# A change to a kernel

A Trainium2 kernel in raw Bass for eight cores. Each change is traced through the code before it is run; then its result is given, and at the end why.

## The inputs

The reference program's inputs, by name, type and shape, before any split over the cores:

~~~text
L0_attn_a_x: float32 [4, 512, 256]
L0_attn_a_qkv_w: float32 [16, 48]
L0_attn_a_conv_w0: float32 [8, 1, 3, 3]
L0_attn_a_conv_b0: float32 [8]
L0_attn_a_conv_w1: float32 [8, 1, 3, 3]
L0_attn_a_conv_b1: float32 [8]
L0_attn_a_proj_w: float32 [16, 16]
L0_attn_a_proj_b: float32 [16]
L0_attn_a_ln_w: float32 [16]
L0_attn_a_ln_b: float32 [16]
L0_attn_b_w_qkv: float32 [768, 256]
L0_attn_b_b_qkv: float32 [768]
L0_ffn_gate_W_packed: int32 [2048, 128]
L0_ffn_gate_scales: float32 [2048, 8]
L0_ffn_up_W_packed: int32 [2048, 128]
L0_ffn_up_scales: float32 [2048, 8]
L0_ffn_down_W_packed: int32 [256, 1024]
L0_ffn_down_scales: float32 [256, 64]
~~~

## The kernel

This version passes the check below. Parts that the changes do not touch are left out, as marked.

~~~python
from collections import namedtuple
from contextlib import ExitStack
import numpy as np
import concourse.bass as bass
from concourse import mybir
P = 128
CORES = 8
PAIR = 2
ROWS, D = 512, 256
RT = ROWS // P
OWN = ROWS // PAIR
QT = OWN // P
GRP = 32
OGRP = GRP // PAIR
KT = D // P
CH = 16
HCH = CH // 2
WIN = 8
HALVES = D // (WIN * CH)
WG = RT * HALVES
BLK = WIN * HCH
F = 2048
NCH = F // P
QB = 32
NH, HD = 16, 16
HG = P // HD
OW = 2 * HD + 1
CHUNK = 6
PR = 3
EPS = 1e-5
ROOT_BITS, ROOT_LINE, ROOT_CUBE, ROOT_LAST = 0x5F202000, 1.6808161, 0.70257502, 0.375
NEG = -1e30
X_EXP = 11
W_EXP = 12
I_EXP = -8
WB_EXP = 6
MAX_EXP = 8
MQK, MKQ = 2 * P, P // PAIR
C_ID = 0
C_MQK = C_ID + P
C_MKQ = C_MQK + MQK
C_COS = C_MKQ + MKQ
C_SIN = C_COS + ROWS
C_ALL = C_SIN + ROWS
QK_STRIP = {1: (0, 512), 0: (512, 256)}
KQ_STRIP = {3: (0, 64), 0: (64, 256), 1: (320, 192), 2: (512, 128)}
STRIPS = 640
PAD = MKQ
SIDE = PAD + STRIPS // 2
KEYS_OF = ({0: (0, P), 1: (1, 0)}, {0: (0, 2 * P), 1: (1, P), 2: (1, 2 * P), 3: (0, 0)})
PICKED = 4
MATRICES = ("gate", "up", "down")
QUARTERS = 4
PIECE = F // QUARTERS
PIECES = ((0, 0), (1, 0), (2, 0), (0, 1), (1, 1), (2, 1), (0, 2), (1, 2), (2, 2), (0, 3), (1, 3), (2, 3))
READY = {piece: n + 1 for n, piece in enumerate(PIECES)}
EARLY = 3
SIGNALS = """
# ... lines 59 to 72 left out
LASTING = """
x_taken x_rows_in attn_b_weights_in a_back0 a_back1 codes_in0 codes_in1 codes_in2 codes_decoded weight_f32_ready weight_hi_ready weight_lo_ready x_out_stored
""".split() + [f"scales_in{n}" for n in range(len(PIECES))]
ROW_SIGNALS = "var_ready rstd_ready xn_ready xt_ready xt_evacuated xt_lo_ready dve_chain".split()
FEED_SIGNALS = ROW_SIGNALS + """
# ... lines 78 to 80 left out
def program(nc, x, x_rows, a_qkv_blocks, a_shifted_blocks, a_proj_blocks, a_taps, a_conv_bias, a_proj_w, a_rows,
# ... lines 82 to 85 left out
    ALU = mybir.AluOpType
    ACT = mybir.ActivationFunctionType
    AX = mybir.AxisListType
    ctx = ExitStack()
    with ctx:
        def sb(name, shape, dt=f32):
            return ctx.enter_context(nc.sbuf_tensor(name, shape, dt))
        s = {}
        for name in SIGNALS + LASTING:
            s[name] = ctx.enter_context(nc.semaphore(name))
        shared = s
        def signals_of(stage, names):
            own = {name: ctx.enter_context(nc.semaphore(f"{name}_{stage}")) for name in names}
            return {**shared, **own}
# ... lines 100 to 104 left out
        cos_t = con[:, C_COS:C_COS + ROWS]
        sin_t = con[:, C_SIN:C_SIN + ROWS]
# ... lines 107 to 121 left out
        wb_hi = sb("wb_hi", [P, KT, 5, NH * HD], f16)
        wb_lo = sb("wb_lo", [P, KT, 5, NH * HD], f16)
# ... lines 124 to 143 left out
        xh, xl = (row_memory[:, (6 + n) * ROWS:(7 + n) * ROWS].bitcast(f16).rearrange("p (k r) -> p k r", k=KT)
                  for n in range(2))
# ... lines 146 to 149 left out
        PRODUCTS = 2 * WG * WIN * WIN * HCH
        CODES_AT = PRODUCTS
        QKV_AT = CODES_AT + 3 * F + 3 * F // 4
        TEMPS_AT = QKV_AT + 2 * F
# ... lines 154 to 169 left out
        banks = ctx.enter_context(nc.psum_tensor("banks", [P, 8, 512], f32))
        def bank(i, n=1):
            return banks[:, i:i + n, :].rearrange("p a b -> p (a b)")
        def chain(eng, sem):
            count = [0]
            def link(ins):
                count[0] += 1
                ins.then_inc(sem, 1)
                eng.wait_ge(sem, count[0])
            return link
        def ln_gather(s, dve, link, tiles):
            for j in tiles:
                ins = nc.vector.bn_aggr(mv[:, j, :], stats[:, j, :])
            link(ins)
            here = slice(tiles[0], tiles[-1] + 1)
            nc.vector.tensor_scalar(veps[:, here], mv[:, here, 1], EPS, 2.0 ** (-2 * X_EXP), ALU.add, ALU.mult
                                    ).then_inc(s["var_ready"], 1)
        def end_stats(dve, link, n):
            for j in range(n * QT, (n + 1) * QT):
                dve.wait_ge(first_feed["f_done"], j + 1)
                ins = nc.vector.bn_stats(stats[:, j, :], X[:, j, :])
            link(ins)
            ln_gather(second_rows, dve, link, range(n * QT, (n + 1) * QT))
        def ln_root(s, pool, tiles, n=0):
            pool.wait_ge(s["var_ready"], n + 1)
            here = slice(tiles[0], tiles[-1] + 1)
            nc.gpsimd.tensor_tensor(rstd[:, here], veps[:, here], half_neg[:, here], ALU.pow).then_inc(s["rstd_ready"], 1)
        def ln_apply(s, dve, src, tiles, n=0):
            dve.wait_ge(s["rstd_ready"], n + 1)
            for j in tiles:
                nc.vector.tensor_scalar(xn[:, j, :], src[:, j, :], mv[:, j, 0:1], rstd[:, j:j + 1],
                                        ALU.subtract, ALU.mult).then_inc(s["xn_ready"], 1)
        def keep_clock(o, count):
            for _ in range(count):
                nc.tensor.matmul(o, w_hi[0][:, F - P:F], w_hi[0][:, F - ROWS:F], start=True, stop=True)
        def turned_bank(n, kt):
            return bank((6, 4)[n] + kt)
        def transpose_rows(s, pe, columns, tiles, n=0):
            for j in tiles:
                pe.wait_ge(s["xn_ready"], j + 1)
                for kt in range(KT):
                    ins = nc.tensor.transpose(turned_bank(n, kt)[:, j * P:(j + 1) * P], columns(xn[:, j, :], kt), ident)
            ins.then_inc(s["xt_ready"], 1)
# ... lines 213 to 228 left out
        R = 3
# ... lines 230 to 233 left out
        LAG = 2
# ... lines 235 to 253 left out
        def wb_piece(w, n):
            return w.rearrange("p k n -> p (k n)")[:, n * D * KT:(n + 1) * D * KT]
        wb_parts = [w[:].rearrange("p k w n -> p k (w n)") for w in (wb_hi, wb_lo)]
        def window_view(t, br, which=None):
            v = t[:, :, which, :] if which is not None else t.rearrange("p a b c -> p a (b c)")
            v = v.rearrange("p a (b c) -> p a b c", c=HCH)
            return v if br == 0 else v.rearrange("p a b c -> p b a c")
        def by_channel(br, g):
            if br:
                return tuple(qk_cols[:, w, g] for w in range(2))
            return tuple(qkv_rows[:, g, w, :].rearrange("p (c t) -> p c t", t=WIN) for w in range(2))
        def by_token(br, which):
            if br:
                return v_cols[:, :, which, :].rearrange("p a (t c) -> p t a c", c=HCH)
            return qkv_rows[:, :, 2 + which, :].rearrange("p g (t c) -> p g t c", c=HCH)
        BYTE_LOW = 0x0F0F0F0F
        FLOAT_BITS = -0x71FF7200
# ... lines 271 to 283 left out
        def decode_values(dve, n):
            m, c2 = PIECES[n]
            dve.wait_ge(s["codes_decoded"], n + 1)
            dve.wait_ge(s[f"scales_in{n}"], 16)
            if n >= 2:
                dve.wait_ge(s["weight_lo_ready"], n - 1)
            g = scale[m][:, c2 * PIECE:(c2 + 1) * PIECE].unsqueeze(1).broadcast_to([P, 2, PIECE])
            nc.vector.scalar_tensor_tensor(wf[n % 2][:].rearrange("p (e n) -> p e n", e=2), mag[n % 2][:],
                                           rpow2[:, m:m + 1], g, ALU.mult, ALU.mult
                                           ).then_inc(s["weight_f32_ready"], 1)
        def piece_of(w, n):
            m, c2 = PIECES[n]
            if m < 2:
                return w[m][:].rearrange("p (k f) -> p k f", k=KT)[:, :, c2 * PIECE:(c2 + 1) * PIECE]
            return w[m][:, 2 * c2 * PIECE:2 * (c2 + 1) * PIECE].rearrange("p (c e h) -> p e c h", e=2, h=D)
        def values_of(n):
            o = wf[n % 2][:].rearrange("p (e n) -> p e n", e=2)
            return o if PIECES[n][0] < 2 else o.rearrange("p e (c h) -> p e c h", h=D)
        def weight_hi(act, n):
            act.wait_ge(s["weight_f32_ready"], n + 1)
            nc.scalar.activation(piece_of(w_hi, n), values_of(n), ACT.Copy).then_inc(s["weight_hi_ready"], 1)
        def weight_lo(dve, n):
            dve.wait_ge(s["weight_hi_ready"], n + 1)
            nc.vector.tensor_tensor(piece_of(w_lo, n), values_of(n), piece_of(w_hi, n), ALU.subtract
                                    ).then_inc(s["weight_lo_ready"], 1)
        LATE_AT = dict(zip((0, 1, 3, 4, 5, 7, 8, 9, 11), range(EARLY, len(PIECES))))
        WB_AT, WB_PIECES = NCH - 6, 5
        HALVED = {0: (0, 1, 2, 3), 3: (1, 2, 3)}
        def halved_by(stage, n):
            return sum(len(HALVED.get(t, ())) for t in range(stage)) + HALVED[stage].index(n) + 1
        def halve(dve, stage):
            for n in HALVED[stage]:
                dve.wait_ge(s["a_product"], WG * stage + 2 * n + 2)
                lower, upper = (prod[stage % 2][:, x * HCH // 2:(x + 1) * HCH // 2, 2 * n:2 * n + 2].rearrange(
                    "p c g b -> p c (g b)") for x in range(2))
                nc.vector.tensor_tensor(lower, lower, upper, ALU.add).then_inc(s["a_halved"], 1)
# ... lines 320 to 339 left out
        def second_half(t, f, m):
            return t[BLK:].rearrange("p f (i a r) -> p f a i r", a=WIN, r=4)[:, f, 4 * m:4 * m + 4]
        def second_turned(f, m):
            return bank(6 + m)[BLK:].rearrange("p (a f i r) -> p f a i r", f=2, i=16, r=4)[:, f]
        def add_attention(dve, n):
            dve.wait_ge(s["x_rows_in"], 16)
            dve.wait_ge(s[f"a_back{n}"], 16 * QT)
            for j in range(n * QT, (n + 1) * QT):
                nc.vector.tensor_tensor(X[:, j], X[:, j], a_back[:, j], ALU.add).then_inc(s["x_taken"], 1)
        def prepare():
            def sync(sp):
                def load_scale(n):
                    m, c2 = PIECES[n]
                    cols = slice(c2 * PIECE, (c2 + 1) * PIECE)
                    sc = (gate_scale_t, up_scale_t, down_scale_t)[m]
                    sp.dma_start(scale[m][:, cols], sc[:, cols].unsqueeze(1).broadcast_to(
                        [D // QB, QB // 2, PIECE])).then_inc(s[f"scales_in{n}"], 16)
                def attn_a(dst, src):
                    sp.dma_start(dst, src).then_inc(s["attn_a_weights_in"], 16)
                for j in range(RT):
                    sp.dma_start(X[:, j], x[0, j * P:(j + 1) * P]).then_inc(s[f"a_x_in{j}"], 16)
# ... lines 361 to 383 left out
                for j in range(RT):
                    dst = scratch[:, j * P * CH:(j + 1) * P * CH].rearrange("c (p w) -> p c w", w=CH)
                    sp.wait_ge(s["a_tok_ready"], j + 1)
                    sp.dma_start(dst, t4[:, j]).then_inc(s[f"a_stored{j // QT}"], 16)
                for o in range(PAIR):
                    sp.wait_ge(s[f"a_stored{o}"], 16 * QT)
                    for t in range(QT):
                        sp.dma_start(a_back[:, QT * o + t],
                                     back[t * CH // QT:(t + 1) * CH // QT, o * OGRP:(o + 1) * OGRP]
                                     ).then_inc(s[f"a_back{o}"], 16)
            def gpsimd(pool):
                nc.gpsimd.memset(half_neg[:], -0.5).then_inc(s["constants_set"], 1)
                nc.gpsimd.memset(zeros[:], 0.0).then_inc(s["constants_set"], 1)
                nc.gpsimd.memset(ones[:], 1.0).then_inc(s["constants_set"], 1)
                nc.gpsimd.memset(two_rows[:], 0.0).then_inc(s["constants_set"], 1)
                pool.wait_ge(s["constants_set"], 4)
                for n in (0, GRP):
                    nc.gpsimd.memset(two_rows[n:n + 1], 1.0).then_inc(s["constants_set"], 1)
                pool.wait_ge(s["constants_set"], 6)
                for n in range(2):
                    pool.wait_ge(s["a_var_ready"], n + 1)
                    here = slice(n * QT, (n + 1) * QT)
                    nc.gpsimd.tensor_tensor(a_rstd[:, here], a_veps[:, here], half_neg[:, here], ALU.pow
                                            ).then_inc(s["a_rstd_ready"], 1)
                pool.wait_ge(s["weight_f32_ready"], 1)
                pool.wait_ge(s["attn_a_weights_in"], 16 * 5)
                xt3 = xna[:].rearrange("p j (t c) -> p (j t) c", c=CH)
                nc.gpsimd.tensor_tensor(xt3, xt3, lb.unsqueeze(1).broadcast_to([P, RT * CH, CH]), ALU.add
                                        ).then_inc(s["a_xn_biased"], 1)
# ... lines 413 to 574 left out
            def vector(dve):
                link = chain(dve, s["dve_chain_a"])
                nc.vector.memset(w_hi[0][:, F - ROWS:F], 0.0).then_inc(s["clock_words_set"], 1)
                def taps_of(br, tap):
                    return conv[:, br, tap, :].unsqueeze(1).broadcast_to([P, WIN, HCH])
# ... lines 580 to 610 left out
                def scale_max_own():
                    dve.wait_ge(s["scale_max_turned"], 1)
                    link(nc.vector.tensor_reduce(smax_own[:], bank(4)[0:3, 0:P], AX.X, ALU.max))
                    nc.vector.tensor_scalar(smax_diag[:], ident[0:3, 0:3], smax_own[:, 0:1], None, ALU.mult
                                            ).then_inc(s["scale_max_spread"], 1)
                def take_projected():
                    dve.wait_ge(s["conv_bias_projected"], 1)
                    nc.vector.tensor_tensor(pb_, pb_, bank(5)[:, 0:CH], ALU.add).then_inc(s["conv_bias_taken"], 1)
                    dve.wait_ge(s["scale_max_all"], 1)
                    nc.vector.tensor_scalar(gmax[:], bank(4)[:, P:P + 3], 1e-30, None, ALU.max
                                            ).then_inc(s["scale_max_taken"], 1)
                def centre_projection():
# ... lines 623 to 631 left out
                    for n, row in enumerate((pb_, pb_w[:])):
                        link(nc.vector.tensor_copy(bias_parts[:, n], row))
                        nc.vector.tensor_tensor(bias_parts[GRP:GRP + 1, n], row[GRP:GRP + 1], bias_parts[GRP:GRP + 1, n],
                                                ALU.subtract).then_inc(s["a_bias_ready"], 1)
                def scale_powers():
                    dve.wait_ge(s["scale_max_taken"], 1)
                    link(nc.vector.tensor_scalar(pow2[:].bitcast(i32), gmax[:].bitcast(i32), 0x7F800000, None,
                                                 ALU.bitwise_and))
                    link(nc.vector.reciprocal(rpow2[:], pow2[:]))
                    link(nc.vector.tensor_scalar(rpow2[:], rpow2[:], 2.0 ** (W_EXP + 14), None, ALU.mult))
                def softmax(br):
                    s64 = score[br][:].rearrange("p g i j -> p (g i) j")
                    S = bank(br).rearrange("p (w j) -> p w j", j=WIN)
                    dve.wait_ge(s["a_summed"], 4 * (br + 1))
                    link(nc.vector.tensor_reduce(smx[br][:], S, AX.X, ALU.max))
                    nc.vector.tensor_tensor(s64, S, smx[br][:].unsqueeze(2).broadcast_to([P, WG * WIN, WIN]),
                                            ALU.subtract).then_inc(s["a_score_shifted"], 1)
                def probabilities(br):
                    s64 = score[br][:].rearrange("p g i j -> p (g i) j")
                    r = rsum[br][:].rearrange("p g i -> p (g i)")
                    dve.wait_ge(s["a_exp_ready"], br + 1)
                    link(nc.vector.tensor_reduce(r, s64, AX.X, ALU.add))
                    link(nc.vector.reciprocal(r, r))
                    nc.vector.tensor_tensor(s64, s64, r.unsqueeze(2).broadcast_to([P, WG * WIN, WIN]), ALU.mult
                                            ).then_inc(s["a_prob_ready"], 1)
                    dve.wait_ge(s["a_prob_ready"], br + 1)
# ... lines 658 to 679 left out
                TH = RT * CH // 2
                full = [P, TH, CH]
                def half_of(t, m):
                    return t[:, m * RT * D // 2:(m + 1) * RT * D // 2].rearrange("p (t c) -> p t c", c=CH)
# ... lines 684 to 726 left out
        def gate_bank(i):
            return bank((0, 1, 6)[i % 3])
        def up_bank(i):
            return bank((2, 3, 7)[i % 3])
        def feed_forward(last):
# ... lines 732 to 735 left out
            G = ROWS // rows
            NST = NCH // G
            per_bank = tiles // 2
            def down_tile(j):
                return bank(4 + j // per_bank)[:, j % per_bank * D:(j % per_bank + 1) * D]
            def sync(sp):
                if not last:
                    sp.wait_ge(s["a_summed"], 16)
                    sp.dma_start(wb32, b_qkv_t.rearrange("(k p) w n -> p k (w n)", p=P)
                                 ).then_inc(s["b_weights_f32_in"], 16)
                if last:
                    sp.wait_ge(s["f_done"], tiles)
                    sp.dma_start(out.rearrange("(j p) w -> p j w", p=P), xn[:, 0:tiles]
                                 ).then_inc(s["x_out_stored"], 16)
                    sp.wait_ge(s["x_out_stored"], 16)
            def gpsimd(pool):
                for n, these in enumerate(parts):
                    ln_root(s, pool, these, n)
            def scalar(act):
# ... lines 755 to 757 left out
                for n, these in enumerate(parts):
                    act.wait_ge(s["xt_ready"], n + 1)
                    cols = slice(these[0] * P, (these[-1] + 1) * P)
                    for kt in range(KT):
                        nc.scalar.copy(xh[:, kt, cols], turned_bank(n, kt)[:, cols]).then_inc(s["xt_evacuated"], 1)
                def gelu(i):
                    act.wait_ge(s["gate_ready"], i + 1)
                    if i >= 2:
                        act.wait_ge(s["inter_ready"], i - 1)
                    nc.scalar.activation(gl[i % 2], gate_bank(i), ACT.Gelu_apprx_tanh, scale=c_ge[:, 0:1]
                                         ).then_inc(s["gelu_ready"], 1)
                def inter_hi(i):
                    act.wait_ge(s["inter_ready"], i + 1)
                    if i >= R:
                        act.wait_ge(s["down_used"], i - R + 1)
                    nc.scalar.copy(ih[i % R], inter[i % R]).then_inc(s["inter_hi_ready"], 1)
# ... lines 774 to 785 left out
            def tensor(pe):
# ... lines 787 to 792 left out
                def even_and_odd(r, kt):
                    return r.rearrange("p (m k) -> p k m", k=KT)[:, kt]
                transpose_rows(s, pe, even_and_odd, parts[0])
                keep_clock(bank(0), 1)
                def hidden(m, i, o, part=None):
                    cols = slice(0, rows) if part is None else slice(part[0] * P, (part[-1] + 1) * P)
                    for g in range(G):
# ... lines 800 to 856 left out
            def vector(dve):
                link = chain(dve, s["dve_chain"])
                def row_stats(these):
                    for j in these:
                        dve.wait_ge(s["x_taken"], j + 1)
                        ins = nc.vector.bn_stats(stats[:, j, :], X[:, j, :])
                    link(ins)
                def low_parts(n):
                    cols = slice(parts[n][0] * P, (parts[n][-1] + 1) * P)
                    for kt in range(KT):
                        dve.wait_ge(s["xt_evacuated"], KT * n + kt + 1)
                        nc.vector.tensor_tensor(xl[:, kt, cols], turned_bank(n, kt)[:, cols], xh[:, kt, cols],
                                                ALU.subtract).then_inc(s["xt_lo_ready"], 1)
                if last:
                    ln_gather(s, dve, link, parts[0])
# ... lines 872 to 888 left out
                def inter_lo(i):
                    dve.wait_ge(s["inter_hi_ready"], i + 1)
                    if i >= R:
                        dve.wait_ge(s["down_used"], i - R + 1)
                    nc.vector.tensor_tensor(il[i % R], inter[i % R], ih[i % R], ALU.subtract
                                            ).then_inc(s["inter_lo_ready"], 1)
# ... lines 895 to 916 left out
                def rows_end(j):
                    dve.wait_ge(s["down_finished"], j // per_bank + 1)
                    nc.vector.scalar_tensor_tensor((xn if last else X)[:, j], down_tile(j), c_dn[:, 0:1], X[:, j],
                                                   ALU.mult, ALU.add).then_inc(s["f_done"], 1)
# ... lines 921 to 929 left out
        va = part([P, RT, NH, OW + 1], f16)
        qf = part([P, 4, ROWS])
        rsin = part([P, 4, ROWS])
        rh = part([P, 4, ROWS], f16)
        rl = part([P, 4, ROWS], f16)
        def turn_bank(t, swap):
            if t == 3:
                return bank(5)[:, swap * OWN:(swap + 1) * OWN]
            return bank((0, 2, 6)[t] + swap)
        def turn_of(t):
            return t // 2, (0, 1, 1, 0)[t]
        def wide(which):
            return ROWS if which else OWN
        def by_core(v):
            return v.rearrange("p (o c k) -> p o c k", o=PAIR, k=OGRP)
        def in_order(v):
            return v.rearrange("p (c o k) -> p o c k", o=PAIR, k=OGRP)
        def own_rows(v):
            return v.rearrange("p (c o k) -> p o c k", o=PAIR, k=OGRP)[:, 0]
        vf = part([P, RT, NH, HD])
        pt = [part([P, 2, STRIPS // 2]) for _ in range(PR)]
        padded = part([P, 2 * PR, 2, SIDE], f16)
        ph_w, pl_w = ([padded[:, x * PR + n] for n in range(PR)] for x in range(2))
        ph, pl = ([w[:, :, PAD:] for w in ws] for ws in (ph_w, pl_w))
        nmax = sb("nmax", [P, NH * QT])
        mxh = sb("mxh", [2 * QT, 2, 2, P], f16)
        rec = sb("rec", [P, QT, CHUNK])
        osc = sb("osc", [P, QT, CHUNK, HD])
        ring = 2
        steps = NH + 2
        AHEAD = 5
        PAIRED = 4
        SHARED = 3
        halves = [range(QT), range(QT, RT)]
        PICK_ORDER = ((0, 0), (1, 0), (1, 1), (1, 2), (1, 3), (0, 2))
        def pick_bank(which, n):
            return bank(n) if which else bank(4 + n // 2)
        def max_bank(q):
            return bank(2) if q else bank(4)
        def score_base(n):
            return ring * (n % 2) if n < PAIRED else 0
        def out_bank(c):
            return bank((6, 7, 3)[c])[:, 0:QT * CHUNK * OW].rearrange("p (j n c) -> p j n c", j=QT, c=OW)
        def column_bank():
            return bank(4, 2)
        def attention_b():
            s = second_rows
            def sync(sp):
                sp.wait_ge(first_feed["down_finished"], 2)
                sp.dma_start(ks[64:67], ring_rows[0:3]).then_inc(s["b_max_row_in"], 16)
                sp.dma_start(qs[64:65], ring_rows[3:4, :, 0:OWN]).then_inc(s["b_max_row_in"], 16)
                def spill_out(t):
                    g, which = turn_of(t)
                    first = (PICKED, HG)[g]
                    rows = slice(HD * first % P, P)
                    for lo, src, ready in ((0, rh, "b_hi_ready"), (1, rl, "b_lo_ready")):
                        sp.wait_ge(s[ready], t + 1)
                        sp.dma_start(spill[which, first:HG * (g + 1), lo, :, 0:wide(which)],
                                     src[rows, t, 0:wide(which)]).then_inc(s[f"b_spilled{t}"], 16)
                def stack(t):
# ... lines 990 to 994 left out
                    dst = (qs, ks)[which]
                    sp.dma_start(dst[0:2 * HD, heads, :], both).then_inc(stacked, 16)
                    if which:
                        sp.dma_start(dst[2 * HD:4 * HD, heads, :], both).then_inc(stacked, 16)
                    else:
                        for c, lo in ((2, 1), (3, 0)):
# ... lines 1001 to 1007 left out
                def max_row(q):
                    max_in = s[f"b_max_in{q % 2}"]
                    if q >= 2:
                        sp.wait_ge(max_in, 32 * (q // 2))
                    for lo in range(2):
                        sp.wait_ge(s["b_max_lo"] if lo else s["b_max_hi"], q + 1)
                        sp.dma_start(qs[65 + lo:66 + lo, 2 * q:2 * q + 2, :].rearrange(
                            "o n (t r) -> o (n t) r", r=P), mxh[:, q % 2, lo, :]).then_inc(max_in, 16)
                spill_out(2)
                max_row(0)
                spill_out(3)
                stack(2)
                max_row(1)
                stack(3)
                for q in range(2, NH // 2):
                    max_row(q)
            def gpsimd(pool):
                for n in range(2):
                    ln_root(s, pool, halves[n], n)
                nc.gpsimd.memset(va[:, :, :, 2 * HD:2 * HD + 1], 1.0).then_inc(s["b_heads_set"], 1)
                nc.gpsimd.memset(padded[:, :, :, 0:PAD].rearrange("p n s c -> p (n s) c"), 0.0
                                 ).then_inc(s["b_pads_set"], 1)
                pool.wait_ge(s["b_heads_set"], 1)
                pool.wait_ge(s["b_pads_set"], 1)
                for t in range(4):
                    w = wide(turn_of(t)[1])
                    pool.wait_ge(s["b_hi_ready"], t + 1)
                    nc.gpsimd.tensor_tensor(rl[:, t, 0:w], qf[:, t, 0:w], rh[:, t, 0:w], ALU.subtract
                                            ).then_inc(s["b_lo_ready"], 1)
                for n in range(NH):
                    if n == 2:
                        pool.wait_ge(s["b_vhi_ready"], 1)
                        nc.gpsimd.tensor_tensor(va[:, :, :, HD:2 * HD], vf, va[:, :, :, 0:HD], ALU.subtract
                                                ).then_inc(s["b_vlo_ready"], 1)
                    pool.wait_ge(s["b_phi_ready"], n + 1)
                    if n >= PR:
                        pool.wait_ge(s["b_av_done"], n - PR + 1)
                    mine = slice(0, 1 if n >= NH - SHARED else 2)
                    nc.gpsimd.tensor_tensor(pl[n % PR][:, mine], pt[n % PR][:, mine], ph[n % PR][:, mine], ALU.subtract
                                            ).then_inc(s["b_plo_ready"], 1)
            def scalar(act):
# ... lines 1049 to 1054 left out
                def parts_hi(t):
                    w = wide(turn_of(t)[1])
                    act.wait_ge(s["b_rope_ready"], t + 1)
                    nc.scalar.copy(rh[:, t, 0:w], qf[:, t, 0:w]).then_inc(s["b_hi_ready"], 1)
                def max_hi(q):
                    act.wait_ge(s["b_max_t_ready"], q + 1)
                    if q >= 2:
                        act.wait_ge(s[f"b_max_in{q % 2}"], 32 * (q // 2))
                    nc.scalar.activation(mxh[:, q % 2, 0, :], max_bank(q)[0:2 * QT, 0:P], ACT.Copy,
                                         scale=2.0 ** -MAX_EXP).then_inc(s["b_max_hi"], 1)
                parts_hi(0)
                parts_hi(1)
                for k, (which, n) in enumerate(PICK_ORDER):
# ... lines 1068 to 1070 left out
                    dst = ks[0:4 * HD, n] if which else qs[0:4 * HD, n:n + 2].rearrange("p n r -> p (n r)")
                    nc.scalar.copy(dst, pick_bank(which, n)[0:4 * HD]).then_inc(s["b_picked_out"], 1)
                max_hi(0)
                parts_hi(3)
                def probabilities(n):
                    act.wait_ge(s["b_kq_ready"], n + 1)
                    if n >= PR:
                        act.wait_ge(s["b_plo_ready"], n - PR + 1)
                    nc.scalar.activation(pt[n % PR].rearrange("p s c -> p (s c)"), column_bank()[:, 0:STRIPS], ACT.Exp,
                                         scale=float(HD) ** -0.5).then_inc(s["b_exp_ready"], 1)
                def probabilities_hi(n):
                    act.wait_ge(s["b_exp_ready"], n + 1)
                    if n >= PR:
                        act.wait_ge(s["b_av_done"], n - PR + 1)
                    nc.scalar.copy(ph[n % PR], pt[n % PR]).then_inc(s["b_phi_ready"], 1)
# ... lines 1086 to 1090 left out
                act.wait_ge(s["b_v_out"], 1)
                act.wait_ge(s["b_heads_set"], 1)
                nc.scalar.copy(va[:, :, :, 0:HD], vf).then_inc(s["b_vhi_ready"], 1)
                for n in range(2, NH):
                    if n % 2 == 0 and n // 2 + 1 < NH // 2:
# ... lines 1096 to 1098 left out
            def tensor(pe):
                def by_half(r, kt):
                    return r[:, kt * P:(kt + 1) * P]
                keep_clock(bank(0), 4)
                transpose_rows(s, pe, by_half, halves[0])
                keep_clock(bank(0), 1)
                def three(o, left, right, half=None):
                    n = 0
                    for a, b_, ready in ((0, 0, "xt_evacuated"), (1, 0, None), (0, 1, "xt_lo_ready")):
                        for kt in range(KT):
                            if half is not None and ready:
                                pe.wait_ge(s[ready], KT * half + kt + 1)
                            ins = nc.tensor.matmul(o, left(a, kt), right(b_, kt),
                                                   start=n == 0, stop=n == 3 * KT - 1)
                            n += 1
                    return ins
                def project(t, swaps=(0, 1)):
                    g, which = turn_of(t)
                    for swap in swaps:
                        three(turn_bank(t, swap)[:, 0:wide(which)],
                              lambda a, kt: (wb_hi, wb_lo)[a][:, kt, 2 * which + swap, g * P:(g + 1) * P],
                              lambda a, kt: (xh, xl)[a][:, kt, :] if which else own_rows((xh, xl)[a][:, kt, :]),
                              half=t if t < 2 and swap == 0 else None).then_inc(s["b_qk_projected"], 1)
                project(0)
                transpose_rows(s, pe, by_half, halves[1], 1)
                project(1)
                project(2)
                def project_values(j):
                    three(bank(6 + j // 2)[:, (j % 2) * D:(j % 2 + 1) * D],
                          lambda a, kt: (xh, xl)[a][:, kt, j * P:(j + 1) * P],
                          lambda a, kt: (wb_hi, wb_lo)[a][:, kt, 4, :]).then_inc(s["b_v_ready"], 1)
                for k, (which, n) in enumerate(PICK_ORDER):
                    pe.wait_ge(s["b_rope_sum"], 4 if which and n >= 2 else 2)
                    w = wide(which)
                    for m in range(1 if which else 2):
                        for lo, (src, ready) in enumerate(((rh, "b_hi_ready"), (rl, "b_lo_ready"))):
                            pe.wait_ge(s[ready], 1 + which)
                            ins = nc.tensor.matmul(pick_bank(which, n)[0:4 * HD, m * w:(m + 1) * w],
                                                   picks[:, n + m, which, lo, :], src[:, which, 0:w],
                                                   start=lo == 0, stop=lo == 1)
                    ins.then_inc(s["b_picked"], 1)
                def row_scores(n):
                    if n < PICKED:
                        pe.wait_ge(s["b_picked_out"], (3, 5, 6, 6)[n])
                    if n == PICKED:
                        pe.wait_ge(s["b_stacked0"], 16 * 5)
                    if n == HG:
                        pe.wait_ge(s["b_stacked1"], 16 * 5)
                    S = bank(score_base(n), ring)
                    for k, (t, (o, w)) in enumerate(QK_STRIP.items()):
                        if n >= 2:
                            pe.wait_ge(s["b_max_taken"], QT * (n - 1 if n > PAIRED else n - 2) + k + 1)
                        nc.tensor.matmul(S[:, o:o + w], qs[0:65, n, t * P:(t + 1) * P], ks[0:65, n, 0:w],
                                         start=True, stop=False, skip_group_check=True)
                        nc.tensor.matmul(S[:, o + w - MQK:o + w], eye_bf, mask_qk,
                                         start=False, stop=True, skip_group_check=True
                                         ).then_inc(s["b_qk_ready"], 1)
                def max_turn(q):
                    pe.wait_ge(s["b_max_taken"], 2 * QT * (q + 1))
                    if q >= 2:
                        pe.wait_ge(s["b_max_lo"], q)
                    nc.tensor.transpose(max_bank(q)[0:2 * QT, 0:P],
                                        nmax[:, 2 * QT * q:2 * QT * (q + 1)], ident
                                        ).then_inc(s["b_max_t_ready"], 1)
                def column_scores(n):
                    if n:
                        pe.wait_ge(s["b_exp_ready"], n)
                    S = column_bank()
# ... lines 1167 to 1175 left out
                def values(n):
                    if n == 0:
                        pe.wait_ge(s["b_v_out"], 1)
                        pe.wait_ge(s["b_vlo_ready"], 1)
                        pe.wait_ge(s["b_pads_set"], 1)
                    pe.wait_ge(s["b_plo_ready"], n + 1)
                    if n >= NH - SHARED:
                        pe.wait_ge(s["b_plo_shared"], n - (NH - SHARED) + 1)
                    for j in range(QT):
                        o = out_bank(n // CHUNK)[:, j, n % CHUNK]
                        for t, (side, at) in KEYS_OF[j].items():
                            for x, part_ in enumerate((ph_w, pl_w)):
                                ins = nc.tensor.matmul(o, part_[n % PR][:, side, at:at + P], va[:, t, n, 0:OW],
                                                       start=t == 0 and x == 0,
                                                       stop=t == len(KEYS_OF[j]) - 1 and x == 1)
                    ins.then_inc(s["b_av_done"], 1)
                pe.wait_ge(s["b_max_row_in"], 32)
                row_scores(0)
                row_scores(1)
                pe.wait_ge(s["b_picked_out"], len(PICK_ORDER))
                project(3)
                max_turn(0)
                row_scores(2)
                row_scores(3)
                pe.wait_ge(s["b_rope_sum"], 6)
                project_values(0)
                project_values(1)
                row_scores(4)
                pe.wait_ge(s["b_rope_sum"], 8)
                column_scores(0)
                project_values(2)
                max_turn(1)
                column_scores(1)
                row_scores(5)
                project_values(3)
                row_scores(6)
                keep_clock(bank(3), 3)
                max_turn(2)
                keep_clock(bank(3), 4)
                column_scores(2)
# ... lines 1216 to 1220 left out
                for n in range(4, steps):
                    if n % 2 == 0 and n < NH - 2:
                        keep_clock(bank(3), 1)
                    if n % 2 == 0 and n // 2 + 1 < NH // 2:
                        max_turn(n // 2 + 1)
                    if n < NH:
                        column_scores(n)
# ... lines 1228 to 1231 left out
            def vector(dve):
                link = chain(dve, s["dve_chain"])
                def low_parts(n):
                    for kt in range(KT):
                        dve.wait_ge(s["xt_evacuated"], KT * n + kt + 1)
                        nc.vector.tensor_tensor(in_order(xl[:, kt, :])[:, n], by_core(turned_bank(n, kt))[:, n],
                                                in_order(xh[:, kt, :])[:, n], ALU.subtract
                                                ).then_inc(s["xt_lo_ready"], 1)
                ln_apply(s, dve, X, halves[0], 0)
                end_stats(dve, link, 1)
                low_parts(0)
                ln_apply(s, dve, X, halves[1], 1)
                low_parts(1)
                dve.wait_ge(s["tables_in"], 16)
                def rope_sums(t):
                    g, which = turn_of(t)
                    w = wide(which)
                    for swap, (dst, table) in enumerate(((qf, cos_t), (rsin, sin_t))):
                        dve.wait_ge(s["b_qk_projected"], 2 * t + swap + 1)
                        o, src, tab = dst[:, t, 0:w], turn_bank(t, swap)[:, 0:w], table
                        if not which:
                            tab = own_rows(table)
                            o, src = (v.rearrange("p (c k) -> p c k", k=OGRP) for v in (o, src))
                        nc.vector.scalar_tensor_tensor(o, src, bqk[:, which, swap, g:g + 1], tab,
                                                       ALU.add, ALU.mult).then_inc(s["b_rope_sum"], 1)
                def rope_add(t):
                    w = wide(turn_of(t)[1])
                    dve.wait_ge(s["b_rope_sum"], 2 * t + 2)
                    nc.vector.tensor_tensor(qf[:, t, 0:w], qf[:, t, 0:w], rsin[:, t, 0:w], ALU.add
                                            ).then_inc(s["b_rope_ready"], 1)
                def values_out(tiles):
                    for j in tiles:
                        dve.wait_ge(s["b_v_ready"], 2 * (j // 2) + 2)
                        ins = nc.vector.scalar_tensor_tensor(
                            vf[:, j],
                            bank(6 + j // 2)[:, (j % 2) * D:(j % 2 + 1) * D].rearrange(
                                "p (n c) -> p n c", c=HD), 2.0 ** -(X_EXP + WB_EXP), bv[:], ALU.mult, ALU.add)
                    if tiles[-1] == RT - 1:
                        ins.then_inc(s["b_v_out"], 1)
                for t in range(3):
                    rope_sums(t)
                    rope_add(t)
                def maxima(n):
                    for k, (t, (o, w)) in enumerate(QK_STRIP.items()):
                        dve.wait_ge(s["b_qk_ready"], QT * n + k + 1)
                        nc.vector.tensor_reduce(nmax[:, QT * n + t:QT * n + t + 1],
                                                bank(score_base(n), ring)[:, o:o + w], AX.X, ALU.max,
                                                negate=True).then_inc(s["b_max_taken"], 1)
                def max_lo(q):
                    dve.wait_ge(s["b_max_hi"], q + 1)
                    if q >= 2:
                        dve.wait_ge(s[f"b_max_in{q % 2}"], 32 * (q // 2))
                    nc.vector.scalar_tensor_tensor(mxh[:, q % 2, 1, :], max_bank(q)[0:2 * QT, 0:P], 2.0 ** -MAX_EXP,
                                                   mxh[:, q % 2, 0, :], ALU.mult, ALU.subtract
                                                   ).then_inc(s["b_max_lo"], 1)
                def rows_out(c):
                    size = min(CHUNK, NH - c * CHUNK)
                    dve.wait_ge(s["b_av_done"], c * CHUNK + size)
                    T = out_bank(c)[:, :, 0:size]
                    r, o = rec[:, :, 0:size], osc[:, :, 0:size]
                    link(nc.vector.reciprocal(r, T[:, :, :, 2 * HD]))
                    for j in range(QT):
                        ins = nc.vector.tensor_reduce(o[:, j], T[:, j, :, 0:2 * HD].rearrange(
                            "p n (x c) -> p n c x", x=2), AX.X, ALU.add)
                    link(ins)
                    link(nc.vector.tensor_tensor(o, o, r.unsqueeze(3).broadcast_to([P, QT, size, HD]), ALU.mult))
                    xo = X[:, 0:QT, c * CHUNK * HD:(c * CHUNK + size) * HD].rearrange("p j (n c) -> p j n c", c=HD)
                    link(nc.vector.tensor_tensor(xo, xo, o, ALU.add))
                maxima(0)
                maxima(1)
                dve.wait_ge(s["b_qk_projected"], 8)
                rope_sums(3)
                max_lo(0)
                rope_add(3)
                maxima(2)
                maxima(3)
                maxima(4)
                values_out(range(2))
                max_lo(1)
                maxima(5)
                values_out(range(2, RT))
                maxima(6)
                for n in range(2, NH - 2):
                    if n % 2 == 0:
                        max_lo(n // 2 + 1)
                    if n + AHEAD < NH:
                        maxima(n + AHEAD)
                rows_out(0)
                rows_out(1)
                for n in range(NH - SHARED, NH):
# ... lines 1322 to 1324 left out
                    nc.vector.tensor_tensor(pl[n % PR][:, mine], pt[n % PR][:, mine], ph[n % PR][:, mine],
                                            ALU.subtract).then_inc(s["b_plo_shared"], 1)
                rows_out(2)
                for j in range(QT):
# ... lines 1329 to 1333 left out
        with nc.Block() as block:
            @block.sync
            def _(sp):
                attention_1.sync(sp)
                feed_1.sync(sp)
                attention_2.sync(sp)
                feed_2.sync(sp)
            @block.gpsimd
            def _(pool):
                attention_1.gpsimd(pool)
                feed_1.gpsimd(pool)
                attention_2.gpsimd(pool)
                feed_2.gpsimd(pool)
            @block.scalar
            def _(act):
                attention_1.scalar(act)
                feed_1.scalar(act)
                attention_2.scalar(act)
                feed_2.scalar(act)
            @block.tensor
            def _(pe):
                attention_1.tensor(pe)
                feed_1.tensor(pe)
                attention_2.tensor(pe)
                feed_2.tensor(pe)
            @block.vector
            def _(dve):
                attention_1.vector(dve)
                feed_1.vector(dve)
                attention_2.vector(dve)
                feed_2.vector(dve)
def shape_constants(half):
    c = np.zeros((P, C_ALL), np.float32)
    i = np.arange(P)
# ... lines 1368 to 1382 left out
def head_picks():
    picks = np.zeros((P, PICKED, 2, 2, 4, HD), np.float16)
    d = np.arange(HD)
    for n in range(PICKED):
        for which, order in enumerate(((0, 1, 1, 0), (0, 1, 0, 1))):
            for c, lo in enumerate(order):
                picks[HD * n + d, n, which, lo, c, d] = 1
    return picks.reshape(P, -1)
def kernel(**inputs):
# ... lines 1392 to 1420 left out
    both = np.stack([bias[:, :, 0:2], np.roll(bias[:, :, 0:2], HD // 2, -1)])
# ... lines 1422 to 1426 left out
    def by_chunk(t):
        return t.T.reshape(-1, NCH // 2, P, 2).swapaxes(2, 3).reshape(-1, F)
    def by_pair(t, rows):
        return t.T.reshape(NCH // 2, rows, D).swapaxes(0, 1).reshape(rows, F)
    def low_bytes(t):
        t = np.ascontiguousarray(t.reshape(P, QUARTERS, 2, PIECE // 2).swapaxes(2, 3)).reshape(P, F)
        return np.ascontiguousarray(t.view(np.uint8).reshape(P, F, t.dtype.itemsize)[:, :, 0])
# ... lines 1434 to 1439 left out
    for core in range(CORES):
        b, half = divmod(core, PAIR)
# ... lines 1442 to 1449 left out
    aps = [nc.dram_tensor(f"in_{n}", v.shape, mybir.dt.from_np(v.dtype), kind="ExternalInput").ap()
           for n, v in per_core[0].items()]
    scratch = nc.dram_tensor("scratch", (CH, ROWS * CH), mybir.dt.float32, kind="Internal").ap()
    spill = nc.dram_tensor("spill", (2, NH, 2, HD, ROWS), mybir.dt.float16, kind="Internal").ap()
    out = nc.dram_tensor("out_dram", (OWN, D), mybir.dt.float32, kind="ExternalOutput").ap()
# ... lines 1455 to 1461 left out
~~~

## The check

Each version is built for the chip and then run in the instruction-level simulator with its race detector on. The run must end, and the outputs must be finite and agree with the reference within bounds. A version can fail by a data race, a semaphore race, a deadlock, NaN or inf, wrong values, a read of memory that it has not written, or a refusal by the build. The simulator fills memory that was never written with NaN and refuses most reads of bytes that still belong to an earlier tile.

## Change 1, to the kernel above

~~~diff
--- before.py
+++ after.py
@@ -967,7 +967,7 @@
         def max_bank(q):
             return bank(2) if q else bank(4)
         def score_base(n):
-            return ring * (n % 2) if n < PAIRED else 0
+            return (6, 0, 2)[n] if n < 3 else 0
         def out_bank(c):
             return bank((6, 7, 3)[c])[:, 0:QT * CHUNK * OW].rearrange("p (j n c) -> p j n c", j=QT, c=OW)
         def column_bank():
@@ -1024,12 +1024,13 @@
             def gpsimd(pool):
                 for n in range(2):
                     ln_root(s, pool, halves[n], n)
-                nc.gpsimd.memset(va[:, :, :, 2 * HD:2 * HD + 1], 1.0).then_inc(s["b_heads_set"], 1)
-                nc.gpsimd.memset(padded[:, :, :, 0:PAD].rearrange("p n s c -> p (n s) c"), 0.0
-                                 ).then_inc(s["b_pads_set"], 1)
-                pool.wait_ge(s["b_heads_set"], 1)
-                pool.wait_ge(s["b_pads_set"], 1)
-                for t in range(4):
+                for t in (0, 2, 3):
+                    if t == 2:
+                        nc.gpsimd.memset(va[:, :, :, 2 * HD:2 * HD + 1], 1.0).then_inc(s["b_heads_set"], 1)
+                        nc.gpsimd.memset(padded[:, :, :, 0:PAD].rearrange("p n s c -> p (n s) c"), 0.0
+                                         ).then_inc(s["b_pads_set"], 1)
+                        pool.wait_ge(s["b_heads_set"], 1)
+                        pool.wait_ge(s["b_pads_set"], 1)
                     w = wide(turn_of(t)[1])
                     pool.wait_ge(s["b_hi_ready"], t + 1)
                     nc.gpsimd.tensor_tensor(rl[:, t, 0:w], qf[:, t, 0:w], rh[:, t, 0:w], ALU.subtract
@@ -1118,16 +1119,25 @@
                         three(turn_bank(t, swap)[:, 0:wide(which)],
                               lambda a, kt: (wb_hi, wb_lo)[a][:, kt, 2 * which + swap, g * P:(g + 1) * P],
                               lambda a, kt: (xh, xl)[a][:, kt, :] if which else own_rows((xh, xl)[a][:, kt, :]),
-                              half=t if t < 2 and swap == 0 else None).then_inc(s["b_qk_projected"], 1)
+                              half=0 if t == swap == 0 else None).then_inc(s["b_qk_projected"], 1)
+                def project_keys(half):
+                    for swap in range(2):
+                        ins = three(in_order(turn_bank(1, swap))[:, half],
+                                    lambda a, kt: (wb_hi, wb_lo)[a][:, kt, 2 + swap, 0:P],
+                                    lambda a, kt: in_order((xh, xl)[a][:, kt, :])[:, half],
+                                    half=half if swap == 0 else None)
+                        if half:
+                            ins.then_inc(s["b_qk_projected"], 1)
                 project(0)
+                project_keys(0)
                 transpose_rows(s, pe, by_half, halves[1], 1)
-                project(1)
+                project_keys(1)
                 project(2)
                 def project_values(j):
                     three(bank(6 + j // 2)[:, (j % 2) * D:(j % 2 + 1) * D],
                           lambda a, kt: (xh, xl)[a][:, kt, j * P:(j + 1) * P],
                           lambda a, kt: (wb_hi, wb_lo)[a][:, kt, 4, :]).then_inc(s["b_v_ready"], 1)
-                for k, (which, n) in enumerate(PICK_ORDER):
+                def pick(which, n):
                     pe.wait_ge(s["b_rope_sum"], 4 if which and n >= 2 else 2)
                     w = wide(which)
                     for m in range(1 if which else 2):
@@ -1139,7 +1149,9 @@
                     ins.then_inc(s["b_picked"], 1)
                 def row_scores(n):
                     if n < PICKED:
-                        pe.wait_ge(s["b_picked_out"], (3, 5, 6, 6)[n])
+                        pe.wait_ge(s["b_picked_out"], (2, 3, 6, 6)[n])
+                    if n == 0:
+                        pe.wait_ge(s["b_rope_sum"], 6)
                     if n == PICKED:
                         pe.wait_ge(s["b_stacked0"], 16 * 5)
                     if n == HG:
@@ -1147,7 +1159,7 @@
                     S = bank(score_base(n), ring)
                     for k, (t, (o, w)) in enumerate(QK_STRIP.items()):
                         if n >= 2:
-                            pe.wait_ge(s["b_max_taken"], QT * (n - 1 if n > PAIRED else n - 2) + k + 1)
+                            pe.wait_ge(s["b_max_taken"], QT * (n - 1 if n >= PAIRED else n - 2) + k + 1)
                         nc.tensor.matmul(S[:, o:o + w], qs[0:65, n, t * P:(t + 1) * P], ks[0:65, n, 0:w],
                                          start=True, stop=False, skip_group_check=True)
                         nc.tensor.matmul(S[:, o + w - MQK:o + w], eye_bf, mask_qk,
@@ -1189,12 +1201,16 @@
                                                        start=t == 0 and x == 0,
                                                        stop=t == len(KEYS_OF[j]) - 1 and x == 1)
                     ins.then_inc(s["b_av_done"], 1)
+                for which, n in PICK_ORDER[0:4]:
+                    pick(which, n)
                 pe.wait_ge(s["b_max_row_in"], 32)
                 row_scores(0)
+                for which, n in PICK_ORDER[4:]:
+                    pick(which, n)
                 row_scores(1)
+                max_turn(0)
                 pe.wait_ge(s["b_picked_out"], len(PICK_ORDER))
                 project(3)
-                max_turn(0)
                 row_scores(2)
                 row_scores(3)
                 pe.wait_ge(s["b_rope_sum"], 6)
@@ -1241,12 +1257,12 @@
                 end_stats(dve, link, 1)
                 low_parts(0)
                 ln_apply(s, dve, X, halves[1], 1)
-                low_parts(1)
                 dve.wait_ge(s["tables_in"], 16)
-                def rope_sums(t):
+                def rope_sums(t, swaps=(0, 1)):
                     g, which = turn_of(t)
                     w = wide(which)
-                    for swap, (dst, table) in enumerate(((qf, cos_t), (rsin, sin_t))):
+                    for swap in swaps:
+                        dst, table = ((qf, cos_t), (rsin, sin_t))[swap]
                         dve.wait_ge(s["b_qk_projected"], 2 * t + swap + 1)
                         o, src, tab = dst[:, t, 0:w], turn_bank(t, swap)[:, 0:w], table
                         if not which:
@@ -1268,9 +1284,17 @@
                                 "p (n c) -> p n c", c=HD), 2.0 ** -(X_EXP + WB_EXP), bv[:], ALU.mult, ALU.add)
                     if tiles[-1] == RT - 1:
                         ins.then_inc(s["b_v_out"], 1)
-                for t in range(3):
-                    rope_sums(t)
-                    rope_add(t)
+                rope_sums(0)
+                rope_add(0)
+                low_parts(1)
+                rope_sums(1)
+                rope_add(1)
+                rope_sums(2, (0,))
+                dve.wait_ge(s["b_hi_ready"], 2)
+                dve.wait_ge(s["b_lo_ready"], 1)
+                nc.vector.tensor_tensor(rl[:, 1], qf[:, 1], rh[:, 1], ALU.subtract).then_inc(s["b_lo_ready"], 1)
+                rope_sums(2, (1,))
+                rope_add(2)
                 def maxima(n):
                     for k, (t, (o, w)) in enumerate(QK_STRIP.items()):
                         dve.wait_ge(s["b_qk_ready"], QT * n + k + 1)
@@ -1299,9 +1323,9 @@
                     link(nc.vector.tensor_tensor(xo, xo, o, ALU.add))
                 maxima(0)
                 maxima(1)
+                max_lo(0)
                 dve.wait_ge(s["b_qk_projected"], 8)
                 rope_sums(3)
-                max_lo(0)
                 rope_add(3)
                 maxima(2)
                 maxima(3)
~~~

### Trace

1. The diff, hunk by hunk.
- `score_base`: row scores 0, 1, 2 now use banks 6–7, 0–1, 2–3, and every later one uses 0–1.
- Pool: `rl` for t=0 comes first, then the two memsets and their waits, then t=2 and t=3. The part for t=1 leaves Pool.
- PE: `project(1)` becomes `project_keys(0)` before the second transposes and `project_keys(1)` after them, in banks 2 and 3.
- PE: the pick loop becomes `pick`, called four times before `row_scores(0)` and twice after it.
- `row_scores`: `b_picked_out` counts become (2, 3, 6, 6), a `b_rope_sum` 6 wait is added for n=0, and `>` becomes `>=` in the `b_max_taken` expression.
- PE: `max_turn(0)` (bank 4) moves before `project(3)` (bank 5).
- DVE: `low_parts(1)` moves after `rope_add(0)`, `rope_sums` takes `swaps`, DVE writes `rl[:, 1]`, and `max_lo(0)` moves before `rope_sums(3)`.

2. Score banks. n=0 writes 6–7. Are these free? `project(2)` put t=2 there (`(0, 2, 6)[t] + swap`), and DVE reads them in `rope_sums(2)`, increments 5 and 6 of `b_rope_sum`. The added wait for 6 covers both.
n=1 writes 0–1, last used by picks (1,0) and (1,1), which are copies 2 and 3 in `PICK_ORDER`; the wait is 3.
n=2 writes 2–3, used by picks (1,2) and (1,3), copies 4 and 5; the wait is 6.
n=3 writes 0–1 again after score 1. The wait is 2·1+k+1 = 3, 4, which is exactly `maxima(1)`.
n=4 follows score 3 in the same banks. The wait is now 2·3+k+1 = 7, 8, which is `maxima(3)`. n=5 waits for 9, 10, which is `maxima(4)`, and n=15 for 29, 30. The `>=` matches the new map.

3. Operands of those scores. Score 0 needs `qs` head 0 from (0,0), copy 1, and `ks` head 0 from (1,0), copy 2. Score 1 needs `qs` head 1, also copy 1, and `ks` head 1, copy 3. Scores 2 and 3 wait for all six. Row 64 comes from the two DMAs behind `b_max_row_in` 32, still waited for before score 0. The counts suffice.

4. Later users of banks 6–7. `project_values(0)` writes bank 6 next. Has `maxima(0)` read it? `max_turn(0)` waited for `b_max_taken` 4 earlier on PE, so `maxima(0)` and `maxima(1)` are finished. Bank 7 is covered by the same wait. `max_turn(1)` writes bank 2 after `b_max_taken` 8, past `maxima(2)`. `keep_clock(bank(3), 3)` follows `row_scores(6)`, which waits for 12. No overlap is left.

5. Split key projection. `project_keys(0)` writes the o=0 columns of bank 2, a complete group of six matmuls, then bank 3. `project_keys(1)` starts a new group in the other columns of the same bank. Does its start flag damage half 0? The Trainium skill's PSUM page says a first matmul clears the written bits of the whole bank but not the data. The half-0 group is already stopped, so no later add to it depends on those bits. Half 1's five later matmuls add only to columns whose bits its own first matmul set. The sum is right.

6. Shapes: `in_order(...)[:, half]` is [128, 16, 16] for output and moving operand, N=256 inside one bank. Weight index 2+swap equals 2·which+swap with which=1, and 0:P is g=0.
Data: `low_parts(n)` fills `in_order(xl)[:, n]`, the same half that PE reads after `xt_lo_ready` 2·half+kt+1. The `xh` evacuation itself is in left-out scalar lines; its `xt_evacuated` wait is printed. `low_parts(1)` may write o=1 of `xl` while PE reads o=0, and those bytes are disjoint.

7. Earlier use of banks 2–3. The feed's up banks were 2, 3, 7. `project_keys(0)` stands behind transposes of rows whose statistics need `rows_end`, hence finished down sums over the last inter chunk, which was computed from the up bank. Those reads are over.

8. Counts of `b_qk_projected`: `project(0)` gives 1, 2; `project_keys(0)` gives none; `project_keys(1)` 3, 4; `project(2)` 5, 6; `project(3)` 7, 8. `rope_sums(t)` waits for 2t+swap+1, which matches, also when t=2 is called in two parts. `rope_add(2)` waits for `b_rope_sum` 6.

9. DVE order. `rope_sums(0)` now runs before `low_parts(1)`. It waits for `b_qk_projected` 1, 2, needing only `xt_lo_ready` 2 from `low_parts(0)`, already issued. PE then transposes half 1 on `xn_ready` 3, 4 from `ln_apply` before it. No cycle. The memory behind `qf` comes from `part`, which is left out; Pool's `va` memset in the same family formerly needed only `ln_root`, an earlier point still. Nothing printed makes it overlap `xn`.

10. `b_lo_ready` now has two incrementing engines. Could a wait for 2 be met by Pool's t=0 and t=2 without DVE? DVE waits `b_lo_ready` 1 before its own write. Pool's t=2 waits `b_hi_ready` 3, which ACT gives after `b_rope_ready` 3, from `rope_add(2)`, which DVE issues after writing `rl[:, 1]`. The PSUM page calls VectorE's queue strict FIFO; moreover `rope_add(2)` waits for sums issued after that write. So the order is Pool 1, DVE 2, Pool 3, Pool 4. PE's wait of 2 for `which=1` covers `rl[:, 1]`, and spills for t=2, 3 wait for 3 and 4.

11. The new DVE subtract reads `qf[:, 1]` and `rh[:, 1]` after `b_hi_ready` 2, which itself follows `b_rope_ready` 2, so the same-engine read after `rope_add(1)` is ordered by a semaphore. All operands are [128, 512] in SBUF, starting at partition 0, so the VectorE page's quadrant hazard does not arise.

12. Pool's memsets come later, with their waits kept. ACT still waits for `b_heads_set` and PE for `b_pads_set`. Pool t=0 needs only `b_hi_ready` 1. No reader is exposed.

13. `max_turn(0)` writes bank 4 after `picked_out` at least 3, so copy 1 of bank 4 is over. `max_hi(0)` follows the six copies on ACT, and picks 5 and 6 precede `row_scores(1)` on PE, so they arrive. `max_lo(0)` then follows `b_max_hi` 1, and PE meanwhile runs `project(3)` in bank 5 after all six copies. `column_scores(0)` writes bank 4 after `b_rope_sum` 8, now later on DVE than `max_lo(0)`.
Hang? DVE's `max_lo(0)` needs ACT, ACT needs `max_turn(0)`, and that needs `maxima(1)`: no loop. The place of `parts_hi(2)` among ACT's copies is not printed, but its need, `rope_add(2)`, does not depend on any copy.

14. Weighing: no fault was met. The riskiest new access is the write of score 0 into banks 6–7, closed by `pe.wait_ge(s["b_rope_sum"], 6)`; next is the shared `b_lo_ready`, closed by DVE's `b_lo_ready` 1 wait and the `rope_add(2)` chain. What remains open is only left-out scalar and `column_scores` lines. The forecast is that the version passes.

Verdict before the run: it passes the check (chance of passing: 82 in 100).

### Result

The version passed the check. It also gave the right result on a Trainium2 chip.

## Why change 1 passed

A near version failed with a data race:

~~~text
PsumBankConflict: PSUM bank conflict (core 0): DVE READ(banks) and the earlier PE WRITE(banks) both use PSUM bank 5, partitions 0-31, and nothing orders them: the earlier instruction is PE instruction #750 and engine DVE is only synchronized with PE instructions through #744.
Prior Instruction I-1541 :  PE Matmult out=[dt.float32@banks_set+2816:[[4096, 128], [1, 256]]] in=[dt.float16@row_memory_set+7680:[[8192, 128], [32, 16], [1, 16]], dt.float16@wb_hi_set+1664:[[2560, 128], [1, 128]]] start_tensor_calc=False stop_tensor_calc=True tile_size=(128, 128) tile_position=(0, 0)  update:S[b_qk_projected]++1
[cut]
~~~

From that version to this one:

~~~diff
--- before.py
+++ after.py
@@ -1325,4 +1325,5 @@
                 maxima(1)
                 max_lo(0)
+                dve.wait_ge(s["b_qk_projected"], 8)
                 rope_sums(3)
                 rope_add(3)
~~~

The tightest spot is bank 5. `turn_bank(3, swap)` puts both turns of t=3 there, swap 0 in columns 0 to 255 and swap 1 in 256 to 511, so `project(3)` writes one bank twice. `rope_sums(3)` by itself waits only for `b_qk_projected` 7 before it reads swap 0, and swap 1 may then still be in the PE. The line that keeps it right is `dve.wait_ge(s["b_qk_projected"], 8)`, which Change 1 leaves in place while moving `max_lo(0)` ahead of it.

The near version differs by that line alone. Its message names the pair: a PE write at `banks_set+2816`, which is 5·512+256, the swap 1 half, and a DVE read of bank 5. DVE was ordered through PE #744 and the writer is #750, six matmuls later: `three` issues 3·KT = 6, so #744 fits the end of swap 0. The columns are disjoint, yet the rule goes by bank: the message states it, and the Trainium skill's PSUM page says that a TensorE write and a VectorE read in one bank and quadrant collide.

Elsewhere, banks 6–7 are freed for score 0 by `b_rope_sum` 6, and the `b_lo_ready` increments are chained Pool, DVE, Pool, Pool. The near version was not run on a chip in what is printed.

The trace in hindsight. No argument about an access above is false; only step 14's "only" is too narrow, since step 9 also left the memory behind `part` open. The acceptance rested mainly on steps 2, 4 and 10, whose counts hold on recounting. The weak place is step 8: it found that 2t+swap+1 "matches" for each `rope_sums`, which is right as a count, but for t=3 a count of 7 does not free bank 5 while swap 1 is written. The trace never mentions DVE's wait for `b_qk_projected` 8, and step 14 ranks other accesses as riskiest, so the outcome was right with its tightest access unexamined. The pass settles step 9's doubt about the memory behind `part`, and step 13's about the place of `parts_hi(2)`, for the simulator; the chip run gave the right result too. Steps 6, 9 and 13 leaned in part on left-out lines.

To carry over. When a change reorders reads around a PSUM bank that holds two matmul groups in the same partitions, check that the reader of the first group waits for the last group's count in that bank, not only for its own, unless the last group's matmuls themselves wait for that read.
